# A change to a kernel

A Trainium2 kernel in Tile for eight cores. Each change is traced through the code before it is run; then its result is given, and at the end why.

## The inputs

The reference program's inputs, by name, type and shape, before any split over the cores:

~~~text
x: bfloat16 [16, 128, 512]
ctx_512: bfloat16 [16, 128, 128]
L0_ffn_gate_weight: bfloat16 [32, 512]
L0_ffn_e_bias: bfloat16 [32]
L0_ffn_w1: bfloat16 [32, 256, 512]
L0_ffn_w2: bfloat16 [32, 512, 256]
L0_ffn_w3: bfloat16 [32, 256, 512]
L0_ffn_shared_w1: bfloat16 [256, 512]
L0_ffn_shared_w2: bfloat16 [512, 256]
L0_ffn_shared_w3: bfloat16 [256, 512]
~~~

## The kernel

This version passes the check below. Parts that the changes do not touch are left out, as marked.

~~~python
import concourse.bass as bass
from concourse import mybir
FH = mybir.dt.float16
BF = mybir.dt.bfloat16
F32 = mybir.dt.float32
I32 = mybir.dt.int32
ALU = mybir.AluOpType
ACT = mybir.ActivationFunctionType
AX = mybir.AxisListType
CORES = ("core_a", "core_b", "hbm")
GROUPS = [list(range(8))]
D = 512
NE = 4
NT = 4
NF = 5
NS = NT * 128
# ... lines 17 to 27 left out
def kernel(tc, ins, outs):
# ... lines 29 to 31 left out
    xg = nc.dram_tensor("xg", [NPAD, D], BF)
    part = nc.dram_tensor("part", [NPAD, D], BF)
    with (
        tc.sbuf_pool(name="cst", bufs=1) as cst,
        tc.sbuf_pool(name="wts", bufs=1) as wts,
        tc.sbuf_pool(name="wk", bufs=2) as wk,
        tc.psum_pool(name="ps", bufs=1) as ps,
    ):
        def ps_s(shape, name, dt=F32):
            return ps.tile(shape, dt, name=name, tag="s", bufs=2)
        def ps_tp(shape, name, dt=BF):
            return ps.tile(shape, dt, name=name, tag="tp", bufs=2)
        def ps_av(shape, name, dt=F32):
            return ps.tile(shape, dt, name=name, tag="av", bufs=2)
        xs = cst.tile([128, 2, D], BF, name="xs")
        cx = cst.tile([128, 2, 128], BF, name="cx")
        nc.sync.dma_start(out=xs[:, 0, :], in_=x[0, :, :])
        nc.scalar.dma_start(out=cx[:], in_=ctxt[:, :, :].rearrange("b t f -> t b f"))
        nc.sync.dma_start(out=xs[:, 1, :], in_=x[1, :, :])
        gwn = cst.tile([32, D], BF, name="gwn")
        nc.scalar.dma_start(out=gwn[:], in_=ins["L0_ffn_gate_weight"][:, :])
        ebb = cst.tile([128, 32], BF, name="ebb")
        nc.scalar.dma_start(out=ebb[:], in_=ins["L0_ffn_e_bias"][:].unsqueeze(0).to_broadcast([128, 32]))
        NW = NE + 1
# ... lines 56 to 59 left out
        for e in [NE, 0, 1, 2, 3]:
            if e < NE:
                s1, s3, s2 = ins["L0_ffn_w1"][e], ins["L0_ffn_w3"][e], ins["L0_ffn_w2"][e]
            else:
                s1, s3, s2 = ins["L0_ffn_shared_w1"][:, :], ins["L0_ffn_shared_w3"][:, :], ins["L0_ffn_shared_w2"][:, :]
            nc.sync.dma_start(out=w1n[e], in_=s1.rearrange("(m p) d -> p m d", p=128))
# ... lines 66 to 72 stand in the diff
        cm = cst.tile([128, 2, 2, 8, 2, 2, 16], BF, name="cm")
        vx = cst.tile([128, 2, 8, 17], BF, name="vx")
        nc.vector.memzero(cm[:, 0])
        nc.vector.memzero(cm[:, 1])
        nc.vector.memset(vx[:, :, :, 16:17], 1.0)
        def copy_keys(b):
            for j in range(2):
                nc.gpsimd.tensor_copy(cm[:, b, j, :, :, j, :], cx[:, b, :].rearrange("p (k d) -> p k d", k=8).unsqueeze(2).to_broadcast([128, 8, 2, 16]))
        h1 = cst.tile([128, 2, D], F32, name="h1")
        q = cst.tile([128, 2, D], BF, name="q")
        qT = cst.tile([128, 2, 4, 128], BF, name="qT")
        kbd = cst.tile([128, 2, 4, 2, 128], BF, name="kbd")
        def stats(src, tag):
# ... lines 86 to 90 left out
            nc.vector.tensor_scalar(out=ve[:], in0=mv[:, 1:2], scalar1=EPS, scalar2=None, op0=ALU.add)
# ... lines 92 to 95 left out
        w1T = [wT[:, e, 0].rearrange("p (c i) -> p c i", c=4) for e in range(NW)]
        w3T = [wT[:, e, 1].rearrange("p (c i) -> p c i", c=4) for e in range(NW)]
        w2T = [wT[:, e, 2].rearrange("p (k d) -> p k d", k=2) for e in range(NW)]
        def w_unit(e, i, eng):
            tile, cols = (ps_tp([128, 1024], "wtp"), 0) if eng == "v" else (ps_s([128, 1024], "wts", BF), 0)
            tp = tile[:]
            for a in range(8):
# ... lines 103 to 106 left out
                nc.tensor.transpose(tp[:, 128 * a:128 * a + 128], src, ident[:])
            if eng == "v":
                nc.vector.tensor_copy(wT[:, e, i], tp)
            else:
                nc.scalar.activation(wT[:, e, i], tp, ACT.Copy)
        wunits = [(e, i) for e in [NE, 0, 1, 2, 3] for i in range(3)]
        def scores(b, cc, gp):
            sp = ps_s([128, 2, 2, 2, 128], "sp")
            for c2 in range(2):
                for j in range(2):
                    for gi in range(2):
                        rows = slice(64 * gp + 32 * gi, 64 * gp + 32 * gi + 32)
# ... lines 119 to 122 left out
        def keysT(b):
            ktp = ps_tp([128, 4, 2, 128], "ktp")
            for c in range(4):
                for j in range(2):
                    nc.tensor.transpose(ktp[:, c, j, :], cm[:, b, j, 2 * c:2 * c + 2].rearrange("p k r j d -> p (k r j d)"), ident[:])
            nc.vector.tensor_copy(kbd[:, b, 0:2], ktp[:, 0:2])
            nc.scalar.activation(kbd[:, b, 2:4], ktp[:, 2:4], ACT.Copy)
        def queriesT(b):
            qtp = ps_tp([128, 4, 128], "qtp")
            for c in range(4):
                nc.tensor.transpose(qtp[:, c, :], q[:, b, 128 * c:128 * c + 128], ident[:])
            nc.vector.tensor_copy(qT[:, b], qtp[:])
        def make_q(b, mv, r):
            rq = wk.tile([128, 1], F32, name="rq")
            nc.vector.tensor_scalar(out=rq[:], in0=r[:], scalar1=0.25, scalar2=None, op0=ALU.mult)
            nc.vector.tensor_scalar(out=q[:, b, :], in0=xs[:, b, :], scalar1=mv[:, 0:1], scalar2=rq[:], op0=ALU.subtract, op1=ALU.mult)
        def normalise(b, pT, v=None, bs=None):
            if v is None:
                v, bs = vx[:, b], slice(b, b + 1)
            for hf in range(2):
                av = ps_av([128, 16, 17], "av")
# ... lines 144 to 150 left out
                nc.vector.tensor_tensor(at[:, 0].rearrange("p (h d) -> p h d", d=16), av[:, :, 0:16], rc[:].unsqueeze(2).to_broadcast([128, 16, 16]), ALU.mult)
                cols = slice(256 * hf, 256 * hf + 256)
                nc.vector.tensor_tensor(h1[:, bs, cols], at[:], xs[:, bs, cols], ALU.add)
        ET = mybir.EngineType
# ... lines 155 to 161 stand in the diff
            copy_keys(1)
# ... lines 163 to 180 stand in the diff
            gwT = cst.tile([128, 4, 32], BF, name="gwT")
# ... lines 182 to 226 stand in the diff
                qTf = wk.tile([128, 4, 128], BF, name="qTf", bufs=1)
                kf = wk.tile([128, 4, 2, 128], BF, name="kf", bufs=1)
                vf = wk.tile([128, 8, 17], BF, name="vf", bufs=1)
                nc.vector.tensor_copy(qTf[:], qT[:, bass.ds(bi, 1)].rearrange("p b c t -> p (b c) t"))
# ... lines 231 to 233 left out
                for g in range(4):
# ... lines 235 to 237 left out
                    nc.vector.tensor_reduce(m[:, :, g, :], sp[:], axis=AX.X, op=ALU.max)
                mn = wk.tile([128, 4, 32], BF, name="mn")
                nc.vector.tensor_scalar(out=mn[:], in0=m[:].rearrange("p c g j -> p (c g j)").unsqueeze(1).to_broadcast([128, 4, 32]), scalar1=-1.0, scalar2=None, op0=ALU.mult)
                mtp = ps_tp([128, 128], "mtp")
                nc.tensor.transpose(mtp[:], mn[:].rearrange("p a h -> p (a h)"), ident[:])
# ... lines 243 to 245 left out
                for cc in range(2):
                    for gp in range(2):
                        sp = ps_s([128, 2, 2, 2, 128], "sp")
                        for gi in range(2):
                            g = 2 * gp + gi
                            rows = slice(32 * g, 32 * g + 32)
                            for c2 in range(2):
                                c = 2 * cc + c2
                                for j in range(2):
                                    h = 8 * c + 2 * g + j
                                    nc.tensor.matmul(sp[:, gi, c2, j, :], lhsT=kf[rows, c, j, :], rhs=qTf[rows, c, :], start=True, stop=False)
                                    nc.tensor.matmul(sp[:, gi, c2, j, :], lhsT=sel32[rows, h:h + 1].to_broadcast([32, 128]), rhs=mT[rows, :], start=False, stop=True)
# ... lines 258 to 261 left out
        xrow = [cst.tile([128, D], BF, name=f"xrow{b}") for b in range(2)]
        xnT = cst.tile([128, 4, 2, 128], BF, name="xnT")
        identh = cst.tile([128, 128], FH, name="identh")
        nc.gpsimd.tensor_copy(identh[:], ident[:])
# ... lines 266 to 275 left out
        dump = cst.tile([128, NF], F32, name="dump")
# ... lines 277 to 282 left out
        emask = cst.tile([128, 4], F32, name="emask")
# ... lines 284 to 292 left out
        basec = cst.tile([128, 4], FH, name="basec")
        nc.gpsimd.tensor_tensor(basec[:], bc_f[:], emask[:], ALU.mult)
        tc_i = cst.tile([128, 2], I32, name="tc_i")
# ... lines 296 to 305 left out
        nc.gpsimd.tensor_tensor(tcol2[:], tc_f[:], half2[:], ALU.mult)
        basea = cst.tile([128, 1], FH, name="basea")
        own = cst.tile([128, 4], F32, name="own")
        nc.gpsimd.tensor_tensor(own[:], basec[:], emask[:], ALU.mult)
        for e in range(1, 4):
            nc.gpsimd.tensor_tensor(own[:, 0:1], own[:, 0:1], own[:, e:e + 1], ALU.add)
        nc.gpsimd.tensor_copy(basea[:], own[:, 0:1])
        NK = 12
        ci = cst.tile([128, NK], I32, name="ci")
# ... lines 315 to 317 left out
        ci2 = cst.tile([128, NF], I32, name="ci2")
# ... lines 319 to 323 left out
        zrow = cst.tile([128, 2, D], BF, name="zrow")
# ... lines 325 to 327 left out
        for k in range(NF):
            rs = slice(NTOK + 128 * k, NTOK + 128 * k + 128)
            nc.sync.dma_start(out=part[rs, :], in_=zrow[:, 0, :])
            nc.sync.dma_start(out=xg[rs, :], in_=zrow[:, 0, :])
        with (
            tc.collective(replica_groups=GROUPS, shared_outs=[cme[:], xg[0:NTOK, :]], sems=3) as cc,
            tc.manual_schedule(engines={ET.PE, ET.Activation, ET.DVE}),
# ... lines 335 to 340 stand in the diff
                mv, r = sB[b]
                xn = wk.tile([128, D], F32, name="xn")
                mr_ = wk.tile([128, 1], F32, name="mr_")
# ... lines 344 to 377 stand in the diff
            sf = wk.tile([128, 2, 8, 4], F32, name="sf")
            nc.vector.tensor_tensor(sf[:].rearrange("p b g k -> p b (g k)"), sc[:], ebb[:].unsqueeze(1).to_broadcast([128, 2, 32]), ALU.add)
            hi = wk.tile([128, 2, 8, 2], F32, name="hi")
            lo = wk.tile([128, 2, 8, 2], F32, name="lo")
# ... lines 382 to 391 left out
            nc.vector.tensor_tensor(gs[:], t1[:], t2[:], ALU.add)
# ... lines 393 to 395 left out
            nc.vector.tensor_copy(v8[:, :, 4:8], v8[:, :, 0:1].to_broadcast([128, 2, 4]))
# ... lines 397 to 400 left out
            nc.vector.scalar_tensor_tensor(out=ms[:].rearrange("p b g k -> p (b g) k"), in0=gr[:].rearrange("p b g -> p (b g)").unsqueeze(2).to_broadcast([128, 16, 4]), scalar=-2.9e38, in1=sf[:].rearrange("p b g k -> p (b g) k"), op0=ALU.is_lt, op1=ALU.mult)
# ... lines 402 to 409 left out
            for b in range(2):
                nc.vector.scalar_tensor_tensor(out=cw[:, b], in0=mr[:, b], scalar=-2.9e38, in1=sc[:, b], op0=ALU.is_lt, op1=ALU.mult, accum_out=sw[:, b:b + 1])
            nc.vector.tensor_scalar(out=sw[:], in0=sw[:], scalar1=1e-20, scalar2=0.4, op0=ALU.add, op1=ALU.mult)
            nc.vector.reciprocal(sw[:], sw[:])
            cwn = wk.tile([128, 2, 32], FH, name="cwn")
            nc.vector.tensor_tensor(cwn[:], cw[:], sw[:].unsqueeze(2).to_broadcast([128, 2, 32]), ALU.mult)
            ctp = ps_tp([32, 2, 128], "ctp", FH)
# ... lines 417 to 422 stand in the diff
                cc.wait_inc(sems[b], incs[b], acquire=[xgv[:, b]])
        BC = lambda t, shape: t.to_broadcast(shape)
        mk = cst.tile([128, 64], F32, name="mk")
        cs = cst.tile([128, 64], F32, name="cs")
        mka = cst.tile([128, 2, 64], F32, name="mka")
        am = amask[:].unsqueeze(2).to_broadcast([128, 2, 64])
        off = cst.tile([128, 2], F32, name="off")
        oA = cst.tile([128, NS], FH, name="oA")
        oB = cst.tile([128, NS], FH, name="oB")
        vbd = cst.tile([128, 2, 64], FH, name="vbd")
        wbd = cst.tile([128, 2, 64], FH, name="wbd")
        bp2 = cst.tile([128, NT, 4], F32, name="bp2")
        idx = cst.tile([128, NT, NE], I32, name="idx")
        wv = cst.tile([128, NT, NE], F32, name="wv")
        nb = cst.tile([128, NE], F32, name="nb")
        ohs = [cst.tile([128, NS], FH, name=f"oh{pr}") for pr in range(2)]
        nc.gpsimd.tensor_tensor(wbd[:], cme[:].unsqueeze(1).to_broadcast([128, 2, 64]), am, ALU.mult)
        with tc.manual_schedule(engines={ET.PE, ET.Activation, ET.DVE}):
# ... lines 441 to 455 stand in the diff
                rw = slice(64 * pr, 64 * pr + 64)
                gp = ps_s([128, 2, 512], "gp")
# ... lines 458 to 468 stand in the diff
                ip = ps_av([128, NT, 2], "ip")
# ... lines 470 to 478 stand in the diff
                nc.tensor.matmul(gps[pr][:, 1, :], lhsT=wbd[rw].rearrange("p a t -> p (a t)"), rhs=o[rw], start=st, stop=not st)
            ow = wk.tile([128, NS], FH, name="ow")
            nc.vector.tensor_tensor(ow[:], gps[pr][:, 1, :], ohs[pr][:], ALU.mult)
            wvp = ps_av([128, NT, 2], "wvp")
            for j in range(NT):
                nc.tensor.matmul(wvp[:, j, :], lhsT=ow[:, 128 * j:128 * j + 128], rhs=ones2[:], start=True, stop=True)
            nc.vector.tensor_copy(wv[:, :, 2 * pr:2 * pr + 2], wvp[:])
        V = nc.vector
        S3 = [128, NE, NF]
        kx = cst.tile([128, NE, NK], F32, name="kx")
        X = cst.tile([128, NE], F32, name="X")
        Xc = cst.tile([128, NE], F32, name="Xc")
        Y = cst.tile([128, NE], F32, name="Y")
# ... lines 492 to 496 left out
        thA = cst.tile([128, NF], F32, name="thA")
        thB = cst.tile([128, NF], F32, name="thB")
        flx = cst.tile([128, NF + 1 + NE], F32, name="flx")
# ... lines 500 to 505 stand in the diff
            V.tensor_tensor(Y[:], Xc[:], X[:], ALU.subtract)
            fb = fio[:].unsqueeze(1).to_broadcast(S3)
            V.tensor_tensor(c1[:], Y[:].unsqueeze(2).to_broadcast(S3), fb, ALU.is_le)
            V.tensor_tensor(sel[:], Xc[:].unsqueeze(2).to_broadcast(S3), fb, ALU.is_gt)
            V.tensor_tensor(sel[:], sel[:], c1[:], ALU.mult)
            V.scalar_tensor_tensor(out=bs3[:], in0=Y[:].unsqueeze(2).to_broadcast(S3), scalar=-128.0, in1=thr[:, 0:NF].unsqueeze(1).to_broadcast(S3), op0=ALU.mult, op1=ALU.add)
            V.tensor_tensor(bs3[:], bs3[:], sel[:], ALU.mult)
            V.tensor_reduce(basef[:], bs3[:].rearrange("p e f -> p f e"), axis=AX.X, op=ALU.add)
            V.tensor_tensor(c1[:], sel[:], emask[:].unsqueeze(2).to_broadcast(S3), ALU.mult)
            V.tensor_reduce(selp[:], c1[:].rearrange("p e f -> p f e"), axis=AX.X, op=ALU.add)
            V.tensor_scalar(out=selp[:], in0=selp[:], scalar1=-8192.0, scalar2=8192.0, op0=ALU.mult, op1=ALU.add)
            V.tensor_tensor(selp[:], selp[:], basef[:], ALU.subtract)
            V.tensor_scalar(out=thA[:], in0=selp[:], scalar1=off[:, 0:1], scalar2=None, op0=ALU.add)
            V.tensor_scalar(out=thB[:], in0=selp[:], scalar1=off[:, 1:2], scalar2=None, op0=ALU.add)
            V.tensor_tensor(c1[:], sel[:], fio[:, 0:NE].unsqueeze(2).to_broadcast(S3), ALU.mult)
            V.tensor_reduce(flx[:, 0:NF], c1[:].rearrange("p e f -> p f e"), axis=AX.X, op=ALU.add)
            V.tensor_scalar(out=sb0[:], in0=Y[:], scalar1=float(NF), scalar2=None, op0=ALU.max)
            V.tensor_tensor(flx[:, NF + 1:], Xc[:], sb0[:], ALU.subtract)
            V.tensor_scalar(out=flx[:, NF + 1:], in0=flx[:, NF + 1:], scalar1=0.0, scalar2=None, op0=ALU.max)
            V.tensor_reduce(flx[:, NF:NF + 1], flx[:, NF + 1:], axis=AX.X, op=ALU.max)
            V.tensor_copy(flxi[:], flx[:])
            V.tensor_tensor(sb0[:], sb0[:], Y[:], ALU.subtract)
            V.tensor_scalar(out=sb0[:], in0=sb0[:], scalar1=128.0, scalar2=float(NS), op0=ALU.mult, op1=ALU.add)
# ... lines 529 to 534 left out
        fidx = cst.tile([128, NF], I32, name="fidx")
        fwv = cst.tile([128, NF], F32, name="fwv")
        fbp = cst.tile([128, NF], F32, name="fbp")
        def further_lists():
            SF = [128, NF, 128]
            ib = iota1[:, 0:128].unsqueeze(1).to_broadcast(SF)
            V.tensor_tensor(fA[:], ib, thA[:].unsqueeze(2).to_broadcast(SF), ALU.is_gt)
            V.tensor_tensor(fB[:], ib, thB[:].unsqueeze(2).to_broadcast(SF), ALU.is_gt)
            V.tensor_tensor(fA[:], fA[:], fB[:], ALU.subtract)
            V.tensor_tensor(iotab[:], iota1[0:64, 0:128].unsqueeze(1).to_broadcast([64, NF, 128]), basef[0:64, :].unsqueeze(2).to_broadcast([64, NF, 128]), ALU.add)
            V.tensor_tensor(v1[:], vbd[:, 0], vbd[:, 1], ALU.add)
            for l, dst, oth, op in ((v1, fo, iotab, ALU.is_equal), (cme, fw, fo, ALU.mult)):
                gp = ps_s([64, 2, 512], "fgp")
                for h, (f0, f1) in enumerate(((0, 4), (4, NF))):
                    n = 128 * (f1 - f0)
                    nc.tensor.matmul(gp[:, h, 0:n], lhsT=l[:], rhs=fA[:, f0:f1].rearrange("p f s -> p (f s)"), start=True, stop=True)
                    V.tensor_tensor(dst[:, f0:f1].rearrange("p f s -> p (f s)"), gp[:, h, 0:n], oth[:, f0:f1].rearrange("p f s -> p (f s)"), op)
            bp = ps_av([128, NF], "fbpp")
            for f in range(NF):
                nc.tensor.matmul(bp[:, f:f + 1], lhsT=fA[:, f], rhs=basea[:], start=True, stop=True)
            V.scalar_tensor_tensor(out=fbp[:], in0=bp[:], scalar=8192.0, in1=dump[:], op0=ALU.add, op1=ALU.min)
            ip = ps_av([128, 2, NF], "fip")
            for f in range(NF):
                nc.tensor.matmul(ip[:, 0, f:f + 1], lhsT=fo[:, f], rhs=tcol2[0:64, 0:1], start=True, stop=True)
                nc.tensor.matmul(ip[:, 1, f:f + 1], lhsT=fw[:, f], rhs=ones2[0:64, 0:1], start=True, stop=True)
            V.tensor_tensor(fidx[:], ip[:, 0], fbp[:], ALU.add)
            V.tensor_copy(fwv[:], ip[:, 1])
        res = h1
        aS = cst.tile([128, 2, 256], BF, name="aS")
        def shared_up():
            for mm in range(2):
                gu = ps_s([128, 2, 512], "gus")
                for i, w in enumerate((w1T, w3T)):
                    for c in range(4):
                        nc.tensor.matmul(gu[:, i, 0:256], lhsT=w[NE][:, c, 128 * mm:128 * mm + 128], rhs=xnT[:, c].rearrange("p b t -> p (b t)"), start=(c == 0), stop=(c == 3))
                sg = wk.tile([128, 512], F32, name="sg")
                nc.scalar.activation(sg[:, 0:256], gu[:, 0, 0:256], ACT.Silu)
                nc.vector.tensor_tensor(aS[:, mm, :], sg[:, 0:256], gu[:, 1, 0:256], ALU.mult)
        def shared_down():
            for b in range(2):
                yp = ps_av([128, D], "yp")
                for k in range(2):
# ... lines 577 to 592 stand in the diff
            for mm in range(2):
                gu = ps_s([128, 2, 512], "gu")
                for i, w in enumerate((w1, w3)):
                    for c in range(4):
                        nc.tensor.matmul(gu[:, i, 0:n], lhsT=w[:, c, 128 * mm:128 * mm + 128], rhs=xT[:, c, 0:n], start=(c == 0), stop=(c == 3))
# ... lines 598 to 609 stand in the diff
                    nc.scalar.activation(ys[:], yp[:], ACT.Copy, scale=wvs[j])
                sct = nc.gpsimd.indirect_dma_start(out=part[:, :], out_offset=bass.IndirectOffsetOnAxis(ap=idxs[j], axis=0), in_=ys[:], in_offset=None, compute_op=ALU.add)
                for o in cur:
                    tc.declare_no_dep(sct.ins, o.ins, reason="slots of one expert are distinct tokens")
# ... lines 614 to 626 stand in the diff
                nc.sync.dma_start(out=natw[:, 3 * f:3 * f + 3], in_=wT[:, bass.ds(ef, 1)].rearrange("p e u f -> p (e u) f"))
# ... lines 628 to 648 stand in the diff
            for e in range(NE):
                rw = slice(64 * (e // 2), 64 * (e // 2) + 64)
                a = e % 2
                extra = nc.values_load(flxi[0:1, NF + 1 + e:NF + 2 + e], min_val=0, max_val=16)
                nc.vector.tensor_copy(sb[:], sb0[:, e:e + 1])
                with tc.For_i(0, extra, 1):
                    iot = wk.tile([128, 128], F32, name="iot")
                    nc.vector.tensor_scalar(out=iot[:], in0=iota1[:, 0:128], scalar1=sb[:], scalar2=None, op0=ALU.add)
                    nc.vector.tensor_scalar(out=sb[:], in0=sb[:], scalar1=128.0, scalar2=None, op0=ALU.add)
                    xA = wk.tile([128, 128], FH, name="xA")
                    nc.vector.tensor_scalar(out=xA[:], in0=iot[:], scalar1=off[:, 0:1], scalar2=None, op0=ALU.is_gt)
                    xB = wk.tile([128, 128], FH, name="xB")
                    nc.vector.tensor_scalar(out=xB[:], in0=iot[:], scalar1=off[:, 1:2], scalar2=-1.0, op0=ALU.is_gt, op1=ALU.mult)
                    bp = ps_av([128, 1], "bpo")
                    nc.tensor.matmul(bp[:], lhsT=xA[:], rhs=basec[:, e:e + 1], start=True, stop=False)
                    nc.tensor.matmul(bp[:], lhsT=xB[:], rhs=basec[:, e:e + 1], start=False, stop=True)
                    bpo = wk.tile([128, 1], F32, name="bpo2")
                    nc.vector.scalar_tensor_tensor(out=bpo[:], in0=bp[:], scalar=8192.0, in1=dump[:, 0:1], op0=ALU.add, op1=ALU.min)
                    gp = ps_s([128, 2, 512], "gpo")
                    for i, l in enumerate((vbd, wbd)):
# ... lines 669 to 673 left out
                    nc.vector.tensor_tensor(owo[:], gp[:, 1, 0:128], oho[:], ALU.mult)
                    ipo = ps_av([128, 2], "ipo")
                    nc.tensor.matmul(ipo[:, 0:1], lhsT=oho[:], rhs=tcol2[:, a:a + 1], start=True, stop=True)
                    nc.tensor.matmul(ipo[:, 1:2], lhsT=owo[:], rhs=ones2[:, a:a + 1], start=True, stop=True)
                    idxo = wk.tile([128, 1], I32, name="idxo")
                    nc.vector.tensor_tensor(idxo[:], ipo[:, 0:1], bpo[:], ALU.add)
                    wvo = wk.tile([128, 1], F32, name="wvo")
                    nc.vector.tensor_copy(wvo[:], ipo[:, 1:2])
                    xr = wk.tile([128, D], BF, name="xr", bufs=8)
                    nc.gpsimd.indirect_dma_start(out=xr[:], out_offset=None, in_=xg[:, :], in_offset=bass.IndirectOffsetOnAxis(ap=idxo[:], axis=0))
                    tp = ps_tp([128, 4, 128], "gtp2")
                    for c in range(4):
                        nc.tensor.transpose(tp[:, c, :], xr[:, 128 * c:128 * c + 128], ident[:])
                    xTo = wk.tile([128, 4, 128], BF, name="xTo")
                    nc.vector.tensor_copy(xTo[:], tp[:])
                    aTo = wk.tile([128, 2, 128], BF, name="aTo")
                    for mm in range(2):
                        gu = ps_s([128, 2, 512], "gu")
                        for i, wT in enumerate((w1T, w3T)):
                            for c in range(4):
                                nc.tensor.matmul(gu[:, i, 0:128], lhsT=wT[e][:, c, 128 * mm:128 * mm + 128], rhs=xTo[:, c], start=(c == 0), stop=(c == 3))
                        sg = wk.tile([128, 512], F32, name="sg")
                        nc.scalar.activation(sg[:, 0:128], gu[:, 0, 0:128], ACT.Silu)
                        nc.vector.tensor_tensor(aTo[:, mm], sg[:, 0:128], gu[:, 1, 0:128], ALU.mult)
# ... lines 698 to 704 stand in the diff
                        tc.add_manual_dep(sct.ins, o.ins.name, SYNC, reason="same rows may be accumulated by the last expert")
        a2 = [natw[:, 4 * b:4 * b + 4].rearrange("p u (r d) -> p (u r) d", r=2) for b in range(2)]
        fa = [cst.tile([128, 8, D], BF, name=f"fa_{b}") for b in range(2)]
        with tc.collective(replica_groups=GROUPS, shared_outs=a2 + [t[:] for t in fa], sems=4) as cc:
            sems = cc.sems
            incs = []
            for b in range(2):
                incs.append(cc.remote_dma_broadcast_einops(a2[b], partv[:, b], remote_sem=sems[b], rearrange="R S p f -> S p R f"))
# ... lines 713 to 718 stand in the diff
                for rr in range(8):
                    nc.tensor.matmul(yp[:], lhsT=ident[:], rhs=a2[b][:, rr, :], start=(rr == 0), stop=(rr == 7))
                nc.vector.tensor_tensor(fin[:], yp[:], res[:, b, :], ALU.add)
                incs.append(cc.remote_dma_broadcast_einops(fa[b][:], fin[:], remote_sem=sems[2 + b], repeat="R p f -> S p R f"))
# ... lines 723 to 726 left out
~~~

## The check

Each version is built for the chip and then run in the instruction-level simulator with its race detector on. The run must end, and the outputs must be finite and agree with the reference within bounds. A version can fail by a data race, a semaphore race, a deadlock, NaN or inf, wrong values, a read of memory that it has not written, or a refusal by the build. The simulator fills memory that was never written with NaN and refuses most reads of bytes that still belong to an earlier tile. Tile gives a tile its slot at its first write; tiles of one tag take their slots in the order in which the code first writes them, while other ready work may be reordered; a deadlock over slots is found when the kernel is built.

## Change 1, to the kernel above

~~~diff
--- before.py
+++ after.py
@@ -66,7 +66,7 @@
             nc.sync.dma_start(out=w3n[e], in_=s3.rearrange("(m p) d -> p m d", p=128))
             nc.sync.dma_start(out=w2n[e], in_=s2.rearrange("(c p) i -> p c i", p=128))
         ident = cst.tile([128, 128], BF, name="ident")
-        nc.gpsimd.memset(ident[:], 1.0)
+        nc.vector.memset(ident[:], 1.0)
         nc.gpsimd.affine_select(ident[:], ident[:], pattern=[[-1, 128]], compare_op=ALU.is_equal, fill=0.0, base=0, channel_multiplier=1)
         mhalf = cst.tile([128, 2], F32, name="mhalf")
         nc.gpsimd.memset(mhalf[:], -0.5)
@@ -155,7 +155,26 @@
         def take(n, eng):
             for _ in range(n):
                 w_unit(*wunits.pop(0), eng)
+        sel32 = cst.tile([128, 32], BF, name="sel32")
+        eye2 = cst.tile([2, 2], F32, name="eye2")
+        mx = cst.tile([128, 2], F32, name="mx")
+        ksq = cst.tile([128, 2, 128], F32, name="ksq")
+        qsq = [cst.tile([128, D], BF, name=f"qsq{b}") for b in range(2)]
+        qn = cst.tile([128, 64], F32, name="qn")
+        kn = cst.tile([128, 16], F32, name="kn")
+        mxb = cst.tile([128, 2], BF, name="mxb")
+        mr2 = cst.tile([2, 1], F32, name="mr2")
+        mqs = cst.tile([1, 2], F32, name="mqs")
+        safe = cst.tile([1, 1], F32, name="safe")
+        unsafe = cst.tile([1, 1], I32, name="unsafe")
+        zw = cst.tile([128, D], BF, name="zw")
+        nc.vector.memset(zw[:], 0.0)
+        def warm(n, dm):
+            for _ in range(n):
+                nc.tensor.matmul(dm[:], lhsT=zw[:, 0:128], rhs=zw[:], start=True, stop=True)
         with tc.manual_schedule(engines={ET.PE, ET.Activation, ET.DVE, ET.Pool}):
+            dm = ps_av([128, D], "dm")
+            warm(5, dm)
             copy_keys(0)
             s0 = stats(xs[:, 0, :], "l1")
             s1 = stats(xs[:, 1, :], "l1")
@@ -163,18 +182,25 @@
             for b in range(2):
                 nc.gpsimd.tensor_copy(vx[:, b, :, 0:16], cx[:, b, :].rearrange("p (k d) -> p k d", k=8))
             keysT(0)
+            warm(2, dm)
             make_q(0, *s0)
             queriesT(0)
-            take(1, "a")
             make_q(1, *s1)
             pA = {}
             pA[0, 0, 0] = scores(0, 0, 0)
             pA[0, 0, 1] = scores(0, 0, 1)
             keysT(1)
             queriesT(1)
+            nc.gpsimd.tensor_tensor(ksq[:], cx[:], cx[:], ALU.mult)
+            for b in range(2):
+                nc.gpsimd.tensor_tensor(qsq[b][:], q[:, b], q[:, b], ALU.mult)
+            nc.gpsimd.tensor_copy(eye2[:], ident[0:2, 0:2])
             pA[0, 1, 0] = scores(0, 1, 0)
             take(1, "v")
+            nc.vector.tensor_reduce(kn[:], ksq[:].rearrange("p b (k d) -> p (b k) d", d=16), axis=AX.X, op=ALU.add)
+            nc.vector.tensor_reduce(mx[:, 1:2], kn[:], axis=AX.X, op=ALU.max)
             pA[0, 1, 1] = scores(0, 1, 1)
+            take(1, "v")
             gtp = ps_tp([128, 4, 32], "gtp")
             for c in range(4):
                 nc.tensor.transpose(gtp[:, c, :], gwn[:, 128 * c:128 * c + 128], ident[0:32, 0:32])
@@ -182,45 +208,29 @@
             nc.vector.tensor_copy(gwT[:], gtp[:])
             pA[1, 0, 0] = scores(1, 0, 0)
             take(1, "v")
+            nc.vector.tensor_reduce(qn[:, 0:32], qsq[0][:].rearrange("p (h d) -> p h d", d=16), axis=AX.X, op=ALU.add)
             normalise(0, [[pA[0, c, g] for g in range(2)] for c in range(2)])
             pA[1, 0, 1] = scores(1, 0, 1)
             take(1, "v")
+            nc.vector.tensor_reduce(qn[:, 32:64], qsq[1][:].rearrange("p (h d) -> p h d", d=16), axis=AX.X, op=ALU.add)
+            nc.vector.tensor_reduce(mx[:, 0:1], qn[:], axis=AX.X, op=ALU.max)
+            nc.vector.tensor_scalar(out=mxb[:], in0=mx[:], scalar1=1.02, scalar2=None, op0=ALU.mult)
             pA[1, 1, 0] = scores(1, 1, 0)
             take(1, "v")
+            mp = ps_tp([2, 128], "mp")
+            nc.tensor.transpose(mp[:], mxb[:], ident[:])
+            nc.vector.tensor_reduce(mr2[:], mp[:], axis=AX.X, op=ALU.max)
             pA[1, 1, 1] = scores(1, 1, 1)
-            take(2, "v")
+            take(1, "v")
+            mq = ps_tp([1, 2], "mq", F32)
+            nc.tensor.matmul(mq[:], lhsT=mr2[:], rhs=eye2[:], start=True, stop=True)
+            nc.vector.tensor_copy(mqs[:], mq[:])
+            nc.vector.tensor_scalar(out=safe[:], in0=mqs[:, 0:1], scalar1=mqs[:, 1:2], scalar2=3600.0, op0=ALU.mult, op1=ALU.is_le)
+            nc.vector.tensor_scalar(out=unsafe[:], in0=safe[:], scalar1=-1.0, scalar2=1.0, op0=ALU.mult, op1=ALU.add)
+            take(1, "v")
+            with nc.allow_low_precision(reason="0/1 values"):
+                nc.vector.tensor_reduce(sel32[:], ident[:].rearrange("p (g h) -> p h g", g=4), axis=AX.X, op=ALU.add)
             normalise(1, [[pA[1, c, g] for g in range(2)] for c in range(2)])
-        sel32 = cst.tile([128, 32], BF, name="sel32")
-        with nc.allow_low_precision(reason="0/1 values"):
-            nc.vector.tensor_reduce(sel32[:], ident[:].rearrange("p (g h) -> p h g", g=4), axis=AX.X, op=ALU.add)
-        mx = cst.tile([128, 2], F32, name="mx")
-        ksq = cst.tile([128, 2, 128], F32, name="ksq")
-        nc.gpsimd.tensor_tensor(ksq[:], cx[:], cx[:], ALU.mult)
-        qn = cst.tile([128, 64], F32, name="qn")
-        kn = cst.tile([128, 16], F32, name="kn")
-        for b in range(2):
-            qsq = wk.tile([128, D], F32, name="xn")
-            nc.gpsimd.tensor_tensor(qsq[:], q[:, b], q[:, b], ALU.mult)
-            nc.vector.tensor_reduce(qn[:, 32 * b:32 * b + 32], qsq[:].rearrange("p (h d) -> p h d", d=16), axis=AX.X, op=ALU.add)
-        nc.vector.tensor_reduce(kn[:], ksq[:].rearrange("p b (k d) -> p (b k) d", d=16), axis=AX.X, op=ALU.add)
-        nc.vector.tensor_reduce(mx[:, 1:2], kn[:], axis=AX.X, op=ALU.max)
-        nc.vector.tensor_reduce(mx[:, 0:1], qn[:], axis=AX.X, op=ALU.max)
-        mxb = cst.tile([128, 2], BF, name="mxb")
-        nc.vector.tensor_scalar(out=mxb[:], in0=mx[:], scalar1=1.02, scalar2=None, op0=ALU.mult)
-        mp = ps_tp([2, 128], "mp")
-        nc.tensor.transpose(mp[:], mxb[:], ident[:])
-        mr2 = cst.tile([2, 1], F32, name="mr2")
-        nc.vector.tensor_reduce(mr2[:], mp[:], axis=AX.X, op=ALU.max)
-        eye2 = cst.tile([2, 2], F32, name="eye2")
-        nc.gpsimd.tensor_copy(eye2[:], ident[0:2, 0:2])
-        safe = cst.tile([1, 1], F32, name="safe")
-        mq = ps_av([1, 2], "mq")
-        nc.tensor.matmul(mq[:], lhsT=mr2[:], rhs=eye2[:], start=True, stop=True)
-        mqs = cst.tile([1, 2], F32, name="mqs")
-        nc.vector.tensor_copy(mqs[:], mq[:])
-        unsafe = cst.tile([1, 1], I32, name="unsafe")
-        nc.vector.tensor_scalar(out=safe[:], in0=mqs[:, 0:1], scalar1=mqs[:, 1:2], scalar2=3600.0, op0=ALU.mult, op1=ALU.is_le)
-        nc.vector.tensor_scalar(out=unsafe[:], in0=safe[:], scalar1=-1.0, scalar2=1.0, op0=ALU.mult, op1=ALU.add)
         slow = nc.values_load(unsafe[0:1, 0:1], min_val=0, max_val=1)
         with tc.If(slow > 0):
             with tc.For_i(0, 2, 1) as bi:
@@ -335,6 +345,8 @@
         ):
             sems = cc.sems
             incs = [None] * 3
+            dm = ps_av([128, D], "dm")
+            warm(8, dm)
             sB = [stats(h1[:, b, :], "l2") for b in range(2)]
             xns, xlos, xtps = [], [], []
             for b in range(2):
@@ -344,34 +356,33 @@
                 nc.vector.tensor_scalar(out=mr_[:], in0=mv[:, 0:1], scalar1=r[:], scalar2=-1.0, op0=ALU.mult, op1=ALU.mult)
                 nc.vector.tensor_scalar(out=xrow[b][:], in0=h1[:, b, :], scalar1=r[:], scalar2=mr_[:], op0=ALU.mult, op1=ALU.add)
                 nc.scalar.activation(xn[:], h1[:, b, :], ACT.Identity, bias=mr_[:], scale=r[:])
-                xns.append(xn)
                 incs[b] = cc.remote_dma_broadcast_einops(xgv[:, b], xrow[b][:], remote_sem=sems[b], repeat="R p f -> S R p f")
                 xtp = ps_tp([128, 2, 4, 128], "xtp")
+                for c in range(4):
+                    nc.tensor.transpose(xtp[:, 0, c, :], xrow[b][:, 128 * c:128 * c + 128], ident[:])
+                xlo = wk.tile([128, D], BF, name="xlo")
+                nc.vector.tensor_tensor(xlo[:], xn[:], xrow[b][:], ALU.subtract)
                 xtps.append(xtp)
-            take(1, "a")
-            for b in range(2):
-                xlo = wk.tile([128, D], BF, name="xlo")
-                nc.vector.tensor_tensor(xlo[:], xns[b][:], xrow[b][:], ALU.subtract)
                 xlos.append(xlo)
-            for b in range(2):
-                for c in range(4):
-                    nc.tensor.transpose(xtps[b][:, 0, c, :], xrow[b][:, 128 * c:128 * c + 128], ident[:])
+                warm(1, dm)
+            lg = ps_av([128, 2, 32], "lg")
+            for b in range(2):
                 for c in range(4):
                     nc.tensor.transpose(xtps[b][:, 1, c, :], xlos[b][:, 128 * c:128 * c + 128], ident[:])
                 xloT = wk.tile([128, 4, 128], BF, name="xloT")
                 nc.vector.tensor_copy(xnT[:, :, b, :], xtps[b][:, 0])
                 nc.scalar.activation(xloT[:], xtps[b][:, 1], ACT.Copy)
-                xlos[b] = xloT
-            lg = ps_av([128, 2, 32], "lg")
-            for b in range(2):
+                warm(1, dm)
                 for c in range(4):
                     nc.tensor.matmul(lg[:, b, :], lhsT=xnT[:, c, b, :], rhs=gwT[:, c, :], start=(c == 0), stop=False)
                 for c in range(4):
-                    nc.tensor.matmul(lg[:, b, :], lhsT=xlos[b][:, c, :], rhs=gwT[:, c, :], start=False, stop=(c == 3))
+                    nc.tensor.matmul(lg[:, b, :], lhsT=xloT[:, c, :], rhs=gwT[:, c, :], start=False, stop=(c == 3))
             G2 = [128, 2, 8]
             en = wk.tile([128, 2, 32], F32, name="en")
             nc.scalar.activation(en[:], lg[:], ACT.Exp, scale=-1.0)
-            take(len(wunits), "a")
+            for _ in range(4):
+                take(1, "a")
+                warm(2, dm)
             nc.vector.tensor_scalar(out=en[:], in0=en[:], scalar1=1.0, scalar2=None, op0=ALU.add)
             sc = wk.tile([128, 2, 32], F32, name="sc")
             nc.vector.reciprocal(sc[:], en[:])
@@ -417,6 +428,8 @@
             for b in range(2):
                 nc.tensor.transpose(ctp[:, b], cwn[:, b], identh[:])
             nc.vector.tensor_copy(cT[:], ctp[:])
+            take(3, "a")
+            warm(3, dm)
             incs[2] = cc.remote_dma_broadcast_einops(cme[:], cT[:].rearrange("e b t -> e (b t)"), remote_sem=sems[2], rearrange="R (S e) (g t) -> S (e R g) t", sizes={"e": 4, "g": 4})
             cc.wait_inc(sems[2], incs[2], acquire=[cme[:]])
             for b in range(2):
@@ -441,15 +454,13 @@
             nc.vector.tensor_scalar(out=mk[:], in0=cme[:], scalar1=0.0, scalar2=None, op0=ALU.is_gt)
             nc.vector.tensor_tensor_scan(cs[:], mk[:], zeros64[:], 0.0, ALU.add, ALU.add)
             nc.vector.tensor_tensor(mka[:], mk[:].unsqueeze(1).to_broadcast([128, 2, 64]), am, ALU.mult)
-            offp = ps_av([128, 2 + NE], "offp")
+            offp = ps_tp([128, 2], "offp", F32)
             for i in range(2):
                 nc.tensor.matmul(offp[:, i:i + 1], lhsT=tri[:, i], rhs=cs[:, 63:64], start=True, stop=True)
-            nc.tensor.matmul(offp[:, 2:2 + NE], lhsT=cs[:, 63:64].to_broadcast([128, 128]), rhs=emask[:], start=True, stop=True)
             nc.vector.tensor_copy(off[:], offp[:, 0:2])
+            nc.vector.scalar_tensor_tensor(out=vbd[:], in0=cs[:].unsqueeze(1).to_broadcast([128, 2, 64]), scalar=off[:, 0:1], in1=mka[:], op0=ALU.add, op1=ALU.mult)
             nc.vector.tensor_scalar(out=oA[:], in0=iota1[:], scalar1=off[:, 0:1], scalar2=None, op0=ALU.is_gt)
-            nc.vector.scalar_tensor_tensor(out=vbd[:], in0=cs[:].unsqueeze(1).to_broadcast([128, 2, 64]), scalar=off[:, 0:1], in1=mka[:], op0=ALU.add, op1=ALU.mult)
             nc.vector.tensor_scalar(out=oB[:], in0=iota1[:], scalar1=off[:, 1:2], scalar2=-1.0, op0=ALU.is_gt, op1=ALU.mult)
-            nc.vector.tensor_copy(nb[:], offp[:, 2:2 + NE])
             bp = ps_av([128, NT, 4], "bp")
             gps = []
             for pr in range(2):
@@ -458,11 +469,6 @@
                 gps.append(gp)
                 for o, st in ((oA, True), (oB, False)):
                     nc.tensor.matmul(gp[:, 0, :], lhsT=vbd[rw].rearrange("p a t -> p (a t)"), rhs=o[rw], start=st, stop=not st)
-                if pr == 0:
-                    for j in range(NT):
-                        nc.tensor.matmul(bp[:, j, :], lhsT=oA[:, 128 * j:128 * j + 128], rhs=basec[:], start=True, stop=False)
-                        nc.tensor.matmul(bp[:, j, :], lhsT=oB[:, 128 * j:128 * j + 128], rhs=basec[:], start=False, stop=True)
-                    nc.vector.scalar_tensor_tensor(out=bp2[:], in0=bp[:], scalar=8192.0, in1=dump[:, 0:NT].unsqueeze(2).to_broadcast([128, NT, 4]), op0=ALU.add, op1=ALU.min)
             ips = []
             for pr in range(2):
                 nc.vector.tensor_tensor(ohs[pr][:], gps[pr][:, 0, :], iota1[:], ALU.is_equal)
@@ -470,9 +476,15 @@
                 ips.append(ip)
                 for j in range(NT):
                     nc.tensor.matmul(ip[:, j, :], lhsT=ohs[pr][:, 128 * j:128 * j + 128], rhs=tcol2[:], start=True, stop=True)
-                if pr:
-                    for k in range(2):
-                        nc.vector.tensor_tensor(idx[:, :, 2 * k:2 * k + 2], ips[k][:], bp2[:, :, 2 * k:2 * k + 2], ALU.add)
+                if pr == 0:
+                    for j in range(NT):
+                        nc.tensor.matmul(bp[:, j, :], lhsT=oA[:, 128 * j:128 * j + 128], rhs=basec[:], start=True, stop=False)
+                        nc.tensor.matmul(bp[:, j, :], lhsT=oB[:, 128 * j:128 * j + 128], rhs=basec[:], start=False, stop=True)
+                    nc.vector.scalar_tensor_tensor(out=bp2[:], in0=bp[:], scalar=8192.0, in1=dump[:, 0:NT].unsqueeze(2).to_broadcast([128, NT, 4]), op0=ALU.add, op1=ALU.min)
+                if pr == 0:
+                    nc.vector.tensor_tensor(idx[:, :, 0:2], ips[0][:], bp2[:, :, 0:2], ALU.add)
+                else:
+                    nc.vector.tensor_tensor(idx[:, :, 2:4], ips[1][:], bp2[:, :, 2:4], ALU.add)
         for pr in range(2):
             rw = slice(64 * pr, 64 * pr + 64)
             for o, st in ((oA, True), (oB, False)):
@@ -500,6 +512,9 @@
         flxi = cst.tile([128, NF + 1 + NE], I32, name="flxi")
         sb0 = cst.tile([128, NE], F32, name="sb0")
         def plan():
+            nbp = ps_av([128, NE], "nbp")
+            nc.tensor.matmul(nbp[:], lhsT=cs[:, 63:64].to_broadcast([128, 128]), rhs=emask[:], start=True, stop=True)
+            V.tensor_copy(nb[:], nbp[:])
             V.tensor_tensor(kx[:], nb[:].unsqueeze(2).to_broadcast([128, NE, NK]), thr[:].unsqueeze(1).to_broadcast([128, NE, NK]), ALU.is_gt)
             V.tensor_reduce(X[:], kx[:], axis=AX.X, op=ALU.add)
             V.tensor_tensor_scan(Xc[:], X[:], zeros64[:, 0:NE], 0.0, ALU.add, ALU.add)
@@ -577,16 +592,19 @@
                     nc.tensor.matmul(yp[:], lhsT=aS[:, k, 128 * b:128 * b + 128], rhs=w2T[NE][:, k, :], start=(k == 0), stop=(k == 1))
                 nc.vector.tensor_tensor(res[:, b, :], yp[:], h1[:, b, :], ALU.add)
         SYNC = mybir.DependencyInfo(mybir.DependencyClass.Sync, mybir.DependencyReason.DATA)
-        prev = []
-        def gather(icol, xT, j):
+        prev, pprev = [], []
+        xrs = {}
+        def gather(key, icol):
             xr = wk.tile([128, D], BF, name="xr", bufs=8)
             nc.gpsimd.indirect_dma_start(out=xr[:], out_offset=None, in_=xg[:, :], in_offset=bass.IndirectOffsetOnAxis(ap=icol, axis=0))
+            xrs[key] = xr
+        def rowsT(key, xT, j):
             tp = ps_tp([128, 4, 128], "gtp2")
             for c in range(4):
-                nc.tensor.transpose(tp[:, c, :], xr[:, 128 * c:128 * c + 128], ident[:])
+                nc.tensor.transpose(tp[:, c, :], xrs[key][:, 128 * c:128 * c + 128], ident[:])
             nc.vector.tensor_copy(xT[:, :, 128 * j:128 * j + 128], tp[:])
-        def ffn_tiles(w1, w3, w2, xT, idxs, wvs):
-            nonlocal prev
+        def ffn_tiles(w1, w3, w2, xT, idxs, wvs, same=False):
+            nonlocal prev, pprev
             nt = len(idxs)
             n = 128 * nt
             aT = wk.tile([128, 2, NS], BF, name="aT")
@@ -598,12 +616,15 @@
                 sg = wk.tile([128, 512], F32, name="sg")
                 nc.scalar.activation(sg[:, 0:n], gu[:, 0, 0:n], ACT.Silu)
                 nc.vector.tensor_tensor(aT[:, mm, 0:n], sg[:, 0:n], gu[:, 1, 0:n], ALU.mult)
-            cur = []
+            if same:
+                cur, prev = prev, pprev
+            else:
+                cur = []
             for j in range(nt):
                 yp = ps_av([128, D], "yp")
                 for k in range(2):
                     nc.tensor.matmul(yp[:], lhsT=aT[:, k, 128 * j:128 * j + 128], rhs=w2[:, k, :], start=(k == 0), stop=(k == 1))
-                ys = wk.tile([128, D], BF, name="ys", bufs=4)
+                ys = wk.tile([128, D], BF, name="ys", bufs=6)
                 if j == 1:
                     nc.vector.tensor_scalar(out=ys[:], in0=yp[:], scalar1=wvs[j], scalar2=None, op0=ALU.mult)
                 else:
@@ -614,13 +635,14 @@
                 for o in prev:
                     tc.add_manual_dep(sct.ins, o.ins.name, SYNC, reason="same rows may be accumulated by the tiles before")
                 cur.append(sct)
-            prev = cur
-        def expert(e):
+            pprev, prev = prev, cur
+        def expert(e, parts):
             xT = wk.tile([128, 4, NS], BF, name="xT")
-            ic = [idx[:, j, e:e + 1] for j in range(NT)]
-            for j in range(NT):
-                gather(ic[j], xT, j)
-            ffn_tiles(w1T[e], w3T[e], w2T[e], xT, ic, [wv[:, j, e:e + 1] for j in range(NT)])
+            for j0, j1 in parts:
+                for j in range(j0, j1):
+                    rowsT((e, j), xT, j)
+                sl = slice(128 * j0, 128 * j1)
+                ffn_tiles(w1T[e], w3T[e], w2T[e], xT[:, :, sl], [idx[:, j, e:e + 1] for j in range(j0, j1)], [wv[:, j, e:e + 1] for j in range(j0, j1)], j0 > 0)
         def further_weights():
             for f in range(NF):
                 ef = nc.values_load(flxi[0:1, f:f + 1], min_val=0, max_val=NE - 1, engines=[ET.SP])
@@ -628,21 +650,42 @@
         def further(f):
             xT = wk.tile([128, 4, 128], BF, name="xTf")
             ic = fidx[:, f:f + 1]
-            gather(ic, xT, 0)
+            rowsT(("f", f), xT, 0)
             ffn_tiles(natw[:, 3 * f].rearrange("p (c i) -> p c i", c=4), natw[:, 3 * f + 1].rearrange("p (c i) -> p c i", c=4), natw[:, 3 * f + 2].rearrange("p (k d) -> p k d", k=2), xT, [ic], [fwv[:, f:f + 1]])
-        shared_up()
-        plan()
-        further_weights()
-        expert(0)
-        further_lists()
-        shared_down()
-        expert(1)
-        further(0)
-        expert(2)
-        for f in (1, 2, 3):
-            further(f)
-        expert(3)
-        further(4)
+        tiles = []
+        for u in ((0,), ("f", 0), (1,), ("f", 1), ("f", 2), (2,), ("f", 3), ("f", 4), (3,)):
+            if len(u) == 2:
+                tiles.append((u, fidx[:, u[1]:u[1] + 1]))
+            else:
+                tiles += [((u[0], j), idx[:, j, u[0]:u[0] + 1]) for j in range(NT)]
+        def G(n):
+            for _ in range(n):
+                gather(*tiles.pop(0))
+        ALL = [(0, NT)]
+        with tc.manual_schedule(engines={ET.Pool}):
+            G(4)
+            shared_up()
+            plan()
+            further_weights()
+            further_lists()
+            G(4)
+            expert(0, ALL)
+            G(2)
+            shared_down()
+            further(0)
+            G(2)
+            expert(1, ALL)
+            G(2)
+            further(1)
+            G(2)
+            further(2)
+            G(2)
+            expert(2, ALL)
+            G(2)
+            further(3)
+            G(1)
+            further(4)
+            expert(3, [(0, 2), (2, NT)])
         more = nc.values_load(flxi[0:1, NF:NF + 1], min_val=0, max_val=16)
         with tc.If(more > 0, preferred_fallthrough_block=False):
             sb = cst.tile([128, 1], F32, name="sb")
@@ -698,7 +741,7 @@
                     yp = ps_av([128, D], "yp")
                     for k in range(2):
                         nc.tensor.matmul(yp[:], lhsT=aTo[:, k], rhs=w2T[e][:, k, :], start=(k == 0), stop=(k == 1))
-                    ys = wk.tile([128, D], BF, name="ys", bufs=4)
+                    ys = wk.tile([128, D], BF, name="ys", bufs=6)
                     nc.scalar.activation(ys[:], yp[:], ACT.Copy, scale=wvo[:])
                     sct = nc.gpsimd.indirect_dma_start(out=part[:, :], out_offset=bass.IndirectOffsetOnAxis(ap=idxo[:], axis=0), in_=ys[:], in_offset=None, compute_op=ALU.add)
                     for o in prev:
@@ -713,6 +756,8 @@
                 for o in prev:
                     tc.add_manual_dep(cc.last_trigger.ins, o.ins.name, SYNC, reason="every scatter of the last expert")
             for b in range(2):
+                dm = ps_tp([128, D], "dm", F32)
+                warm(24 if b == 0 else 2, dm)
                 cc.wait_inc(sems[b], incs[b], acquire=[a2[b]])
                 fin = cst.tile([128, D], BF, name=f"fin{b}")
                 yp = ps_av([128, D], "yp")
~~~

### Trace

1. Hunks in order.
   - `ident` memset moves from gpsimd to vector.
   - Safety-test tiles are allocated earlier, and `qsq` becomes two `cst` tiles, with new `zw` and `warm`. The first manual block gains a `dm` on tag `av`, squares, reductions, `mp` and `mq` on tag `tp`, and shifted `take` calls.
   - The old safety block goes.
   - The collective block gets its own `dm`. The `xlo` work moves into the first loop, and `take(len(wunits), "a")` becomes a loop of four takes.
   - After `cT`: `take(3, "a")` and `warm(3, dm)`.
   - `offp` moves to `tp`, the `nb` matmul moves into `plan()`, and the `bp` matmuls move after the first `ip`.
   - Gather is split from transposes. `ffn_tiles` gets `same`, `ys` gets 6 bufs, and the tail is manual on Pool.
   - The last collective gets a `dm` on `tp`.

2. `ident`: vector memset, then `nc.gpsimd.affine_select(ident[:], ident[:], ...)`. Both name the same tile, so Tile orders write before read. Closed.

3. PSUM total. Tag `s`: `[128, 2, 2, 2, 128]` F32 is 4096 B, two banks, two bufs, so 4 banks. Tag `tp`: `[128, 1024]` BF is 2048 B, so 2 banks; `dm` on `tp` as `[128, 512]` F32 is also 2048 B. Tag `av`: 2 banks. The sum is 8 banks, which the Trainium skill gives as the whole of PSUM per partition. The new tiles fit existing slots.

4. Does `dm` starve `av` in the first block? It is last written by `warm(2, dm)` after `keysT(0)`. `normalise(0, ...)` makes the next `av` tile later in program order, so the slot is free by then. In the collective block `dm` and `lg` are the two live `av` tiles, and no other printed `av` tile is made before the last `warm(3, dm)`. Each wait points backwards in program order.

5. The safety test in the new order. `qsq[b]` is written on Pool after both `make_q` calls. `qn[:, 0:32]` and `qn[:, 32:64]` are both written before the max over `qn`. `mx[:, 1:2]` and `mx[:, 0:1]` are both written before `mxb`. `mp` is BF like its input `mxb`. `mq` is `[1, 2]` F32 from `mr2` `[2, 1]` and `eye2` `[2, 2]`, as before. Pool touches only SBUF. `zw` is set before any `warm`. No missing writer here.

6. Who now writes each weight slab? `wunits = [(e, i) for e in [NE, 0, 1, 2, 3] for i in range(3)]` has 15 entries, and `take` pops one per trip.
   - Before, first block: 1 ("a") + 1 + 1 + 1 + 1 + 2 = 7. Collective: `take(1, "a")`, then `take(len(wunits), "a")` takes the remaining 7. Total 15.
   - After, first block: one each after `pA[0, 1, 0]`, `pA[0, 1, 1]`, `pA[1, 0, 0]`, `pA[1, 0, 1]`, `pA[1, 1, 0]` and `pA[1, 1, 1]`, and one after `unsafe`. That is 7, leaving 8.
   - Collective: the early `take(1, "a")` is removed. `for _ in range(4): take(1, "a")` reaches 11, and `take(3, "a")` reaches 14.
   - One entry is left: the last, `(3, 2)`.

7. Could an omitted line take it? After the old `take(len(wunits), "a")` the list was empty, so a later hidden `take` would have popped an empty list in the passing version. An earlier hidden take would have to sit in a helper, in the `slow` branch or in the constant setup; none is printed, and the two manual blocks' take sites are all printed. The printed lines therefore show 14 of 15. `w_unit` is called only by `take` among the printed lines.

8. What entry `(3, 2)` writes: `nc.scalar.activation(wT[:, e, i], tp, ACT.Copy)` with e = 3, i = 2, that is `wT[:, 3, 2]`. Its reader is `w2T = [wT[:, e, 2]...]`, and `expert(3, ...)` passes `w2T[3]` to `nc.tensor.matmul(yp[:], lhsT=aT..., rhs=w2[:, k, :], ...)`. These bytes have no printed writer. `further_weights` also copies `wT[:, bass.ds(ef, 1)]` with `max_val=NE - 1`, which includes slab 3 when `ef` is 3. So the down projection of expert 3 always reads 1024 never-written columns per partition.

9. Remaining places: the routing block. `offp` on `tp` has a single-matmul group per column. `av` first writes: `ip` of pr 0, then `bp`. `bp2` and `idx[:, :, 0:2]` consume both before `ip` of pr 1 needs a slot, so two slots suffice. `nb` is written in `plan()` before `kx` reads it.

10. Gathers. The tiles number 4 + 1 + 4 + 1 + 1 + 4 + 1 + 1 + 4 = 21; the `G` calls are 4+4+2+2+2+2+2+2+1 = 21. Eight are issued before `expert(0)`. The next `G(2)` needs gathers 0 and 1 consumed, and `expert(0)` stands before it. Before `expert(1)`, 12 are issued and indices 5 to 8 are needed. Before `expert(2)`, 18 are issued and 11 to 14 needed. Before `expert(3)` all 21 are out. With 8 `xr` slots, each wait is on earlier code, so no cycle. `fidx` is written by `further_lists()` before `("f", 0)` is gathered.

11. Scatters of expert 3 in two parts. Part one: `prev` is the scatter of `further(4)`, and `cur` becomes two. At the end `pprev` is further 4's list and `prev` the two. Part two with `same`: `cur` is the two, `prev` is further 4's. The new scatters wait on further 4 and are declared independent of the first two, which hold distinct tokens. `prev` ends with all four, which `cc.last_trigger` waits on. The accumulating DMAs stay ordered, as the Trainium skill asks of accumulates to the same bytes.

12. The final `dm` on `tp` is written only by PE and never read. `warm` writes it before each wait, with nothing depending on it.

13. Ranking. The missed `w_unit(3, 2)` is certain on every schedule from the printed lines; no deadlock or race was found. The forecast is a read of never-written bytes of `wT[:, 3, 2]`, met at the latest in expert 3's down matmul. NaN further along would be the consequence of that read. The residual doubt is one hidden `take`.

Verdict before the run: it reads memory that it has not written, or goes out of bounds (chance of passing: 10 in 100).

### Result

The version read memory that it had not written, or went out of bounds.

~~~text
concourse.bass_interp.WorkerFailure: Worker process crashed during simulation: 1 (exit code 1), 2 (exit code 1), 3 (exit code 1), 4 (exit code 1), 5 (exit code 1), 6 (exit code 1), 7 (exit code 1), 8 (exit code 1)
Worker 1 raised RuntimeError: Attempt to read data for sbuf tensor wT_145 (id: 19) accessed memory that's partially uninitialized
(The other workers' errors are in this exception's `raised`, and on stderr.)
~~~

## Trying a fix

Steps 6 to 8 found this fault. The message's wT_145 is the tile `wT`, read while partially uninitialized: the printed `take` calls pop 14 of the 15 units, so the slab `wT[:, 3, 2]` is never written. Draining the list at `take(3, "a")` supplies it.

~~~diff
--- before.py
+++ after.py
@@ -429,5 +429,5 @@
                 nc.tensor.transpose(ctp[:, b], cwn[:, b], identh[:])
             nc.vector.tensor_copy(cT[:], ctp[:])
-            take(3, "a")
+            take(len(wunits), "a")
             warm(3, dm)
             incs[2] = cc.remote_dma_broadcast_einops(cme[:], cT[:].rearrange("e b t -> e (b t)"), remote_sem=sems[2], rearrange="R (S e) (g t) -> S (e R g) t", sizes={"e": 4, "g": 4})
~~~

Seven units go in the first block and four in the loop, so the patched call takes the last four, `(3, 2)` among them, before any expert reads its weights. The extra tile has tag `s`, whose slots the Activation copies free in order; no PSUM is added. The remaining risk is a race or wrong value in the gathers, scatters or last collective that the early stop hid; steps 10 and 11 hold there. Chance of passing: 88 in 100.

The patched version passed the check.

The run confirms that popping the whole list leaves no unwritten read and that the values agree with the reference; the patched version was not run on a chip. The patch cures the fault and gives up nothing of the change: the moved takes and every `warm` stay. It does not show which instruction read the slab first, and the change's other hunks passed only together.

## Why change 1 failed

The deciding rule is the check's: a DMA's or an ordinary matmul's read of SBUF bytes that nothing wrote is refused. Before the change `take(len(wunits), "a")` protected these lines, since it emptied the list whatever the earlier calls had left; fixed counts do not. A chip would be harmed too (not run): the matmul would multiply by whatever those bytes held, and the scatters would add that into `part`.

The trace in hindsight. Step 6 decided it with the count of 14 out of 15, and steps 7 and 8 followed the entry to its missing writer and its readers; all three hold. Step 7 allowed for a hidden `take` in left-out lines; the failure, and the pass once every remaining entry is taken, settle that doubt. Step 13 said "at the latest" the down matmul, and the message names the tensor, not the instruction. The patched version leaves the PSUM slot counts, gather order and scatter chain of steps 3 to 5 and 9 to 12 as they were, and it passed.

To carry over. When a change redistributes calls that pop work from a list and replaces a drain such as `take(len(wunits), "a")` by fixed counts, add up every call against the list's length and name the entry left over and its reader.
